# A change to a kernel

A Trainium2 kernel in raw Bass. Each change is traced through the code before it is run; then its result is given, and at the end why.

## The inputs

From the reference program:

~~~python
kernel_name = 'mk_pixart_resid_d4_seqx_r8_5deb8b'
~~~

The reference program's inputs, by name, type and shape:

~~~text
x: float32 [4, 512, 128]
ctx_1024: float32 [4, 77, 128]
condB_tau: float32 [4]
fside_BxS2_0: float32 [4, 77]
condB_pt: float32 [4]
_lenS2: int32 [4]
L0_xcond_Wq: float32 [128, 128]
L0_xcond_bq: float32 [128]
L0_xcond_Wk: float32 [128, 128]
L0_xcond_bk: float32 [128]
L0_xcond_Wv: float32 [128, 128]
L0_xcond_bv: float32 [128]
L0_xcond_Wo: float32 [128, 128]
L0_xcond_bo: float32 [128]
L0_ffn_router_w: float32 [128, 16]
L0_ffn_router_b: float32 [16]
L0_ffn_w1: float32 [16, 128, 256]
L0_ffn_b1: float32 [16, 256]
L0_ffn_w2: float32 [16, 256, 128]
L0_ffn_b2: float32 [16, 128]
L1_xcond_Wq: float32 [128, 128]
L1_xcond_bq: float32 [128]
L1_xcond_Wk: float32 [128, 128]
L1_xcond_bk: float32 [128]
L1_xcond_Wv: float32 [128, 128]
L1_xcond_bv: float32 [128]
L1_xcond_Wo: float32 [128, 128]
L1_xcond_bo: float32 [128]
L1_ffn_Wr: float32 [128, 8]
L1_ffn_br: float32 [8]
L1_ffn_W1: float32 [8, 128, 256]
L1_ffn_b1: float32 [8, 256]
L1_ffn_W2: float32 [8, 256, 128]
L1_ffn_b2: float32 [8, 128]
L2_xcond_W_a: float32 [128, 128]
L2_xcond_W_c: float32 [128, 256]
L2_ffn_in_proj_w: float32 [384, 128]
L2_ffn_in_proj_b: float32 [384]
L2_ffn_out_w: float32 [128, 128]
L2_ffn_out_b: float32 [128]
L2_ffn_ln1_g: float32 [128]
L2_ffn_ln1_b: float32 [128]
L2_ffn_router_w: float32 [8, 128]
L2_ffn_router_b: float32 [8]
L2_ffn_w1: float32 [8, 128, 128]
L2_ffn_b1: float32 [8, 128]
L2_ffn_w2: float32 [8, 128, 128]
L2_ffn_b2: float32 [8, 128]
L2_ffn_ln2_g: float32 [128]
L2_ffn_ln2_b: float32 [128]
L3_xcond_Wq: float32 [128, 128]
L3_xcond_bq: float32 [128]
L3_xcond_Wk: float32 [128, 128]
L3_xcond_bk: float32 [128]
L3_xcond_Wv: float32 [128, 128]
L3_xcond_bv: float32 [128]
L3_xcond_Wo: float32 [128, 128]
L3_xcond_bo: float32 [128]
L3_ffn_gate_w: float32 [16, 128]
L3_ffn_gate_bias: float32 [16]
L3_ffn_w1: float32 [16, 64, 128]
L3_ffn_w2: float32 [16, 128, 64]
L3_ffn_w3: float32 [16, 64, 128]
L3_ffn_ws1: float32 [64, 128]
L3_ffn_ws2: float32 [128, 64]
L3_ffn_ws3: float32 [64, 128]
~~~

## The kernel

This version passes the check below. Parts that the changes do not touch are left out, as marked.

~~~python
import functools
from contextlib import ExitStack
import numpy as np
import concourse.bass as bass
from concourse import mybir
from concourse.alu_op_type import AluOpType as ALU
F32 = mybir.dt.float32
BF16 = mybir.dt.bfloat16
U32 = mybir.dt.uint32
I32 = mybir.dt.int32
ACT = mybir.ActivationFunctionType
AX = mybir.AxisListType
P = 128
NB = 4
# ... lines 15 to 17 left out
SK = 77
CK = NB * SK
NH = 16
DK = P // NH
NG = 4
HPG = NH // NG
PAIRS = NH // 2
EPS = 1e-5
ATT_SCALE = float(np.float32(1.0) / np.sqrt(np.float32(DK)))
BIG = 1e30
POOL_FROM = 2
WINDOW, DEV_POW, MASKED = 16.0, 128.0, 1e9
PLACES = {
    0: {"M0": (0, 0, 0), "M1": (1, 0.7, 0), "M2": (2, 2, 0), "M3": (3, 3, 0), "MT": (5, 3, 7),
        "front": (1, 0, 3), "R": (2, 4, 5), "CT": (7, 6, 7), "Q": (2, 2, 3), "stats+": (0, 6, 0),
        "norm+": (0, 7, 0), "front+": (2, 0, 3), "stats": (1, 0, 0), "norm": (0, 1, 0)},
    2: {"M0": (0, 0, 0), "M1": (1, 1, 0), "M2": (2, 2, 0), "M3": (5, 5, 2), "MT": (7, 5, 7),
        "front": (1, 0, 2), "R": (2, 3, 3), "CT": (7, 6, 7), "Q": (2, 3, 3), "stats+": (2, 7, 2),
        "norm+": (0, 7, 0), "front+": (0, 0, 1), "stats": (0, 0, 0), "norm": (0, 1, 0)},
    5: {"front": (0, 0, 1), "R": (5, 5, 5), "CT": (7, 6, 7), "M0": (0, 0, 0), "M1": (1, 0, 0),
        "M2": (2, 1, 0), "M3": (4, 3, 1), "MT": (4, 3, 6), "Q": (2, 3, 3), "stats+": (0, 3, 0),
        "norm+": (0, 7, 0), "front+": (0, 0, 2)},
    6: {"M0": (0, 0, 0), "M1": (1, 1, 0), "M2": (2, 2, 0), "M3": (3, 3, 0), "MT": (6, 3, 7),
        "front": (2, 0, 3), "R": (3, 4, 4), "CT": (7, 6, 7), "Q": (2, 2, 3), "stats+": (0, 6, 0),
        "norm+": (0, 7, 0), "front+": (1, 0, 2), "stats": (0, 0, 0), "norm": (0, 1, 0)},
    7: {"front": (1, 1, 3), "R": (1, 3, 3), "CT": (7, 6, 8), "stats": (0, 0, 0), "norm": (0, 2, 0)},
}
ROUTED_PLACES = {
    1: {("stats", 0): (0, 7.1, 0)},
    2: {("norm", 0): (0, 0.5, 0), ("front", 0): (1.2, 0, 1.5), ("R", 0): (2.5, 2.5, 3), ("rank", 0): (3.5, 0, 0),
        ("slots", 0): (0, 3.5, 0), ("stats", 1): (0, 7.1, 0)},
    3: {("norm", 1): (0, 0.1, 0), ("front", 1): (0.5, 0, 1), ("R", 1): (1.5, 1.5, 2), ("rank", 1): (2.5, 0, 0),
        ("slots", 1): (0, 2.5, 0), ("stats", 2): (0, 3.2, 0), ("norm", 2): (0, 3.4, 0), ("ends", 0): (6.5, 3.6, 0),
        ("front", 2): (5.5, 0, 5.5), ("rows", 0): (0, 5.5, 0), ("values", 0): (0, 5.6, 0), ("R", 2): (7.2, 7.2, 7), ("rank", 2): (7.6, 0, 0),
        ("slots", 2): (0, 7.6, 0)},
}
FIRST_PLACES = [((0, 0, 0), "Q", 0, 1), ((0, 0.5, 0), "stats", 0, 3), ((1, 0, 1), "front", 0, 2), ((3, 3, 0), "M0", 0, 1),
# ... lines 55 to 62 stand in the diff
             ((7, 7, 7), "MT", 2, 2), ((0, 7.5, 0), "combine1", 1, 3), ((0, 7.5, 0), "stats", 2, 3)],
    (2, 2): [((0, 0, 0), "norm", 2, 3), ((2, 0, 2), "front", 2, 3),
             ((3, 3, 3), "Q", 2, 3), ((7, 7, 6), "M0", 2, 3), ((7, 7, 6), "M1", 2, 3), ((7, 7, 7), "M2", 2, 3),
             ((7, 7, 7), "M3", 2, 3), ((7, 7, 7), "MT", 2, 3)],
}
SORTED_PLACES = {
    2: {("stats", 0): (0, 3.2, 0), ("norm", 0): (0, 3.4, 0), ("front", 0): (5, 0, 5), ("stats", 1): (0, 6.1, 0)},
    3: {("norm", 1): (0, 0.1, 0), ("front", 1): (1, 0, 1), ("R", 0): (2, 2, 3),
        ("rank", 0): (3, 0, 0), ("slots", 0): (0, 3, 0), ("stats", 2): (0, 5.2, 0)},
}
EPILOGUE = {0: (3.5, 7, 7), (0, 3): (0.2, 3, 3), 2: (3.5, 5, 6), (2, 1): (0.9, 6, 6), (2, 2): (1.5, 5, 6), (2, 3): (0.5, 5, 5),
            6: (3.5, 7, 7), 7: (3.5, 8, 8)}
ATTN, ROUTED, SORTED, LOCAL, MHA, GLU = "attn", "routed", "sorted", "local", "mha", "glu"
LAYERS = [ATTN, ROUTED, ATTN, SORTED, LOCAL, MHA, ATTN, GLU]
NL = len(LAYERS)
ATTN_NO = {0: 0, 2: 1, 6: 2}
EXPERTS = {1: 16, 3: 8, 5: 8, 7: 16}
HIDDEN_CHUNKS = {1: 2, 3: 2, 5: 1}
GLU_PAIRS = 9
HALVES = 2
HT_TILES = NT // HALVES
SLOT_TILES = {3: HT_TILES + EXPERTS[3] - 1}
QUADS = {L: [range(t, min(t + TPB, n)) for t in range(0, n, TPB)] for L, n in SLOT_TILES.items()}
TOPK = 4
R_TILES = HT_TILES * TOPK + EXPERTS[1] - 1
R_REGION = HT_TILES * P + P
R_QUADS = [range(t, min(t + TPB, R_TILES)) for t in range(0, R_TILES, TPB)]
R_STEPS = HALVES * len(R_QUADS)
def r_quad(n):
    h, q = divmod(n, len(R_QUADS))
    return h, R_QUADS[q]
def r_rows(n):
    return 16 * sum(len(r_quad(m)[1]) for m in range(n % 4, n + 1, 4))
TABLE = {}
TABLE_N = 0
for _name, _n in (("below", 64), ("edges", 16), ("iota_16", 8)):
    TABLE[_name] = (TABLE_N, TABLE_N + _n)
# ... lines 100 to 149 left out
def build(nc, A, out):
    with ExitStack() as ctx:
# ... lines 152 to 184 left out
        stats = sb("stats", [P, TPB, 6])
# ... lines 186 to 402 left out
        def plan(u, engine):
            L, b = u
            todo = []
            which = ("pe", "dve", "act").index(engine)
            if u == (0, 0):
                return sorted([(at[which], *x) for at, *x in FIRST_PLACES], key=lambda x: x[0])
            if u in LATE_PLACES:
                todo = [(at[which], *x) for at, *x in LATE_PLACES[u]]
                if L + 1 < NL and LAYERS[L + 1] == SORTED:
                    todo += [(at[which], stage, L + 1, n) for (stage, n), at in SORTED_PLACES.get(b, {}).items()]
                todo.sort(key=lambda x: x[0])
                return todo
            v = following(u)
            if v:
                todo += [(stage, *v) for stage in (("M0", "M1", "M2", "M3", "MT") if LAYERS[v[0]] == ATTN
                                                   else ("front", "R", "CT") if LAYERS[v[0]] == MHA
                                                   else ("stats", "norm", "front", "R", "CT"))]
            v = ahead(u, 2)
            if v:
                todo += [(stage, *v) for stage in ("front", "Q")]
            v = ahead(u, 3)
            if v:
                todo += [("stats", *v), ("norm", *v)]
            todo = [(PLACES[L][x[0] + "+" * (x[0] in ("stats", "norm", "front") and LAYERS[x[1]] == ATTN)][which], *x)
                    for x in todo]
            if L + 1 < NL and LAYERS[L + 1] in (ROUTED, SORTED):
                places = ROUTED_PLACES if LAYERS[L + 1] == ROUTED else SORTED_PLACES
                todo += [(at[which], stage, L + 1, n) for (stage, n), at in places.get(b, {}).items()]
            todo.sort(key=lambda x: x[0])
            return todo
        BEFORE = ([(stage, 0, 0) for stage in ("keys", "stats", "blocks", "norm", "values", "front", "Q", "split", "M0", "M1")]
                  + [("stats", 0, 1)] + [(stage, 0, 0) for stage in ("M2", "M3", "MT")]
                  + [(stage, 0, 1) for stage in ("norm", "front")] + [("stats", 0, 2), ("norm", 0, 2)])
        norms = [("in", L, b) for stage, L, b in BEFORE if stage == "stats"]
        for L, b in units:
            if LAYERS[L] == SORTED:
                if b == 0:
                    norms += [("in", L, NB - 1)]
                continue
            if LAYERS[L] == ROUTED:
                if b == 0:
                    norms += [("in", L, NB - 1), ("in", L + 1, 0), ("in", L + 1, 1)]
                continue
            if LAYERS[L] == LOCAL:
                if b == 0:
                    norms += [("in", L, 0), ("in", L, 1), ("in", L, 2), ("in", L + 1, 0), ("in", L, 3), ("in", L + 1, 1),
                              ("in", L + 1, 2), ("in", L + 1, 3)]
                continue
            if LAYERS[L] == MHA and b == 0:
                norms += [("ln1", L, c) for c in range(NB)]
            norms += [("in", *v) for _, stage, *v in plan((L, b), "dve")
                      if stage == "stats"]
            if LAYERS[L] == MHA:
                norms.append(("ln2", L, b))
        n_in = {x[1:]: i + 1 for i, x in enumerate(x for x in norms if x[0] == "in")}
        QD = [nc.dram_tensor(f"q_parts{u}", (P, 3, SQ), BF16, kind="Internal").ap() for u in range(1, len(attn_units))]
        def t1_placed(eng, u):
            eng.wait_ge(s_t1[u], 16 * (12 if u < 1 else 3))
        def t2_placed(eng, u):
            eng.wait_ge(s_t2[u], 16 * (12 if u < 1 else 3))
        def q_parts_free(eng, u):
            if u < 1:
                t1_placed(eng, u)
                t2_placed(eng, u)
            else:
                eng.wait_ge(s_qd, 16 * u)
        def values_summed(eng, n):
            u, p = divmod(n, PAIRS)
            g = p // 2
            if g % 2:
                eng.wait_ge(*slots.is_made(("PV", *attn_units[u], g // 2)))
            else:
                eng.wait_ge(s_pv, 2 * u + g // 2 + 1)
        def glu_summed(eng, n):
            b, p = divmod(n, GLU_PAIRS)
            if p < GLU_PAIRS - 1:
                eng.wait_ge(s_yglu, (GLU_PAIRS - 1) * b + p + 1)
            else:
                eng.wait_ge(*slots.is_made(("Y", 7, b)))
        block = ctx.enter_context(nc.Block())
        @block.tensor
        def _(pe):
# ... lines 485 to 500 left out
            def front(L, b):
                turn(("T", L, b), XN[:, TPB * b:TPB * b + TPB, :], s_xn, n_in[L, b])
# ... lines 503 to 509 left out
            def values(a):
                k = start(("V", a), SMALL)
                for b in range(NB):
                    mm = pe.matmul(PS[0:SK, k, 128 * b:128 * b + 128], ctxT[:, SK * b:SK * b + SK],
                                   wattn[:, a, 2, :], start=True, stop=True)
                finish(("V", a), mm)
            def k_prep(a):
                keys(a)
                values(a)
            def project_q(L, b):
                have(("T", L, b))
                k = start(("Q", L, b), SMALL)
                finish(("Q", L, b), pe.matmul(PS[:, k, :], wattn[:, ATTN_NO[L], 0, :], XT[:, b, :],
                                              start=True, stop=True))
            def max_scores(L, b, i, groups=range(NG)):
                u = n_attn[L, b]
                if i == 0 and groups[0] == 0:
                    t1_placed(pe, u)
                    pe.wait_ge(s_ks1[ATTN_NO[L]], 16 * 12)
                    pe.wait_ge(s_drow, 16 * 3)
                    pe.wait_ge(s_pick, 2)
                for g in groups:
                    k = start(("M", L, b, i, g), SMALL)
                    o = PS[:, k, 0:HPG * SK].rearrange("p (h s) -> p h s", h=HPG)
                    finish(("M", L, b, i, g),
                           pe.matmul(o, T1[:, u % QS, g, 128 * i:128 * i + 128],
                                     KS1[:, HPG * g:HPG * g + HPG, SK * b:SK * b + SK], start=True, stop=True))
            def turn_max(L, b):
                u = n_attn[L, b]
                pe.wait_ge(s_nmx, u + 1)
                k = start(("MT", L, b), SMALL)
                for i in range(TPB):
                    mm = pe.transpose(PS[0:2 * NH, k, 128 * i:128 * i + 128], nmx2[:, u % 2, i, :], ident)
                finish(("MT", L, b), mm)
            def attn_unit(L, b, hook):
# ... lines 545 to 562 left out
                if u == 0:
                    project_q(0, 1)
                for p in range(PAIRS):
# ... lines 566 to 580 left out
                    if p == 0:
                        have(("MT", L, b))
# ... lines 583 to 721 left out
                    mm = pe.transpose(PS[0:1, k, 128 * x:128 * x + 128], r1[:, 1, x:x + 1], ident)
                finish(("TE", L, h), mm)
            r_regs = [pe.alloc_register(f"pe_expert{i}") for i in range(TPB)]
            def routed_turn(n):
                m = len(r_quad(n)[1])
                pe.wait_ge(s_rxs[n % 4], r_rows(n))
                k = start(("RX", n), SMALL)
                for i in range(m):
                    mm = pe.transpose(PS[:, k, 128 * i:128 * i + 128], RXS(n)[:, i, :], ident)
                finish(("RX", n), mm)
            def routed_hidden(n):
                have(("RX", n))
                pe.wait_ge(s_rw1, n + 1)
                k = start(("RH", n), WIDE)
                for i in range(len(r_quad(n)[1])):
                    for c in range(2):
                        a = 256 * i + 128 * c
                        mm = pe.matmul(PS[:, k + a // 512, a % 512:a % 512 + 128], RW1[n % 2][:, a:a + 128],
                                       RXT[:, n % 2, 128 * i:128 * i + 128], start=True, stop=True)
                finish(("RH", n), mm)
            def routed_values(n):
                h, some = r_quad(n)
                have(("RH", n))
                if some[0] == 0:
                    have(("TE", 1, h))
                regs = r_regs[0:len(some)]
                pe.reg_load(regs, r_row[0:1, h, 1, some[0]:some[-1] + 1])
                at = [pe.snap(r, min_val=0, max_val=(EXPERTS[1] - 1) * 256) for r in regs]
                k = start(("RY", n), ACC)
                for i in range(len(some)):
                    o = PS[:, k, 128 * i:128 * i + 128]
                    for c in range(2):
                        pe.matmul(o, RHT[:, n % 2, 256 * i + 128 * c:256 * i + 128 * c + 128],
                                  RW2_ALL[:, 128 * c:4096 - 128 + 128 * c][:, bass.ds(at[i], 128)], start=(c == 0), stop=False)
                    mm = pe.matmul(o, RSEL[:, bass.ds(at[i] // 2, 128)], RPB, start=False, stop=True)
                finish(("RY", n), mm)
# ... lines 758 to 764 stand in the diff
                    if n < R_STEPS:
                        routed_turn(n)
                    if 1 <= n <= R_STEPS:
                        routed_hidden(n - 1)
                    if n >= 2:
# ... lines 770 to 781 stand in the diff
                for b in (2 * h, 2 * h + 1):
                    have(("T", L, b))
                k = start(("R", L, h), SMALL)
                for i in range(HT_TILES):
                    b, t = 2 * h + i // TPB, i % TPB
                    mm = pe.matmul(PS[:, k, 8 * i:8 * i + 8], XT[:, b, 128 * t:128 * t + 128], rw[L],
                                   start=True, stop=True)
                finish(("R", L, h), mm)
            def sorted_rank(L, h):
                pe.wait_ge(s_sel, 1)
                pe.wait_ge(s_mask, h + 1)
                k = start(("P", L, h), SMALL)
                n = EXPERTS[L]
                for back in range(1, HT_TILES + 1):
                    pe.matmul(PS[:, k, n * back:n * (HT_TILES + 1)], ones, mask_of[:, 0:n * (HT_TILES + 1 - back)],
                              start=(back == 1), stop=False, skip_group_check=True)
                pe.matmul(PS[:, k, n:n * HT_TILES], upper, mask_of[:, n:n * HT_TILES], start=False, stop=False,
                          skip_group_check=True)
                finish(("P", L, h), pe.matmul(PS[:, k, 0:n], upper, mask_of[:, 0:n], start=False, stop=True,
                                              skip_group_check=True))
            expert_at = {}
            w1_rows = w1[3][:, :, :].rearrange("p e h -> p (e h)")
            w2_rows = [w2[3][:, :, :, :].rearrange("p e c d -> p (e c d)")[:, 128 * c:2048 - 128 + 128 * c] for c in range(2)]
            def sorted_turn(L, h, q):
                n = len(QUADS[L]) * h + q
                if q == 0:
                    pe.wait_ge(s_te, h + 1)
                for t in QUADS[L][q]:
                    expert_at[h, t] = pe.value_load(tile_expert[0:1, h, t:t + 1], min_val=0, max_val=(EXPERTS[L] - 1) * 256)
                pe.wait_ge(s_xs[n % 2], 16 * (n // 2 + 1))
                k = start(("XT", L, h, q), SMALL)
                for i in range(len(QUADS[L][q])):
                    mm = pe.transpose(PS[:, k, 128 * i:128 * i + 128], XS[:, n % 2, i, :], ident)
                finish(("XT", L, h, q), mm)
            def sorted_hidden(L, h, q):
                n = len(QUADS[L]) * h + q
                have(("XT", L, h, q))
# ... lines 819 to 845 left out
            def sorted_layer(L):
                turn_x, hidden, turn_h, values = (functools.partial(f, L) for f in (
# ... lines 848 to 859 left out
                values(0, 0)
# ... lines 861 to 865 left out
                values(0, 1)
                turn_h(0, 2)
                values(0, 2)
                turn_h(0, 3)
                values(0, 3)
# ... lines 871 to 878 left out
                values(1, 0)
# ... lines 880 to 884 left out
                values(1, 1)
# ... lines 886 to 888 left out
                values(1, 2)
                turn_h(1, 3)
                values(1, 3)
# ... lines 892 to 951 left out
            def stage_of(stage, L, b):
                if stage in ("stats", "norm", "blocks", "split", "slots", "rows", "combine0", "combine1") or (stage == "values" and LAYERS[L] == ROUTED):
# ... lines 954 to 961 left out
                elif stage == "values":
                    values(0)
# ... lines 964 to 969 left out
                elif stage == "Q" and (L, b) != (0, 1):
                    project_q(L, b)
                elif stage == "Q":
                    pass
                elif stage == "MT":
# ... lines 975 to 979 left out
                else:
                    max_scores(L, b, int(stage[1]))
            for x in BEFORE:
                stage_of(*x)
            for n, (L, b) in enumerate(units):
# ... lines 985 to 993 left out
                def hook(step, early=False):
                    if prev and step == end[1] and L == 6 and not early:
                        attn_out(*prev)
                    for at, stage, *v in todo:
                        if int(at) != step:
                            continue
                        if (LAYERS[L] == ATTN and stage[0] == "M" and stage != "MT"
                                and not ((L, b) in LATE_PLACES and step == PAIRS - 1)):
                            max_scores(*v, int(stage[1]), range(NG // 2) if early else range(NG // 2, NG))
# ... lines 1003 to 1012 left out
        def _(dve):
# ... lines 1014 to 1028 left out
            def norm_stats(which, L, b, src):
                n = norms.index((which, L, b))
                if n >= 1:
                    dve.wait_ge(s_stat, n)
                for i in range(TPB):
                    ins = dve.bn_stats(stats[:, i, :], src[:, i, :])
                link(ins)
                for i in range(TPB):
                    ins = dve.bn_aggr(mv[:, n % 2, i, :], stats[:, i, :])
                ins.then_inc(s_stat, 1)
            def norm_apply(which, L, b, src, dst):
                n = norms.index((which, L, b))
# ... lines 1041 to 1049 left out
            def norm_scaled(which, L, b, src, mid, gain, added, dst):
                n = norms.index((which, L, b))
# ... lines 1052 to 1065 left out
            def front_apply(L, b):
                norm_apply("in", L, b, tiles(X, b), tiles(XN, b))
            def front(L, b):
                front_stats(L, b)
                front_apply(L, b)
# ... lines 1071 to 1094 left out
            def values(a):
                k = made(("V", a))
                dve.wait_ge(s_pool0, 3)
                v = PS[0:SK, k, :].rearrange("s (b h d) -> s b h d", b=NB, h=NH)
                bias = row(f"bv{a}", SK).rearrange("s (h d) -> s h d", h=NH)
                for half in range(2):
                    for sub in range(2):
                        hs = slice(8 * half + 4 * sub, 8 * half + 4 * sub + 4)
                        c0 = 16 * half + 8 * sub
                        for b in range(NB):
                            ins = dve.tensor_tensor(V2[:, b, hs, c0:c0 + DK], v[:, b, hs, :], bias[:, hs, :], ALU.add)
                read(("V", a), ins)
                settled(("V", a))
                dve.engine_nop().then_inc(s_v2, 1)
            def k_prep(a):
                keys(a)
                values(a)
            def split_q(L, b):
                u = n_attn[L, b]
                q = qparts
                settled(("Q", L, b))
                if u:
                    dve.wait_ge(s_q3, u)
                    q_parts_free(dve, u - 1)
                link(dve.tensor_tensor(qr[:, :], qf[:, :], q[:, 0, :], ALU.subtract))
                link(dve.tensor_copy(q[:, 1, :], qr[:, :]))
                dve.tensor_tensor(q[:, 2, :], qr[:, :], q[:, 1, :], ALU.subtract).then_inc(s_q3, 1)
            def max_scores(L, b, i):
                u = n_attn[L, b]
                if u >= 1 and i == 0:
                    dve.wait_ge(s_nmx, u)
                for g in range(NG):
                    job = ("M", L, b, i, g)
                    k = made(job)
                    read(job, dve.tensor_reduce(nmx[:, u % 2, i, HPG * g:HPG * g + HPG],
                                                PS[:, k, 0:HPG * SK].rearrange("p (h s) -> p h s", h=HPG),
                                                AX.X, ALU.max, negate=True))
# ... lines 1132 to 1167 left out
            def top(values, n=16):
                for i in range(TPB):
                    ins = dve.max(v8[:, i, :], values[:, i, 0:n])
                link(ins)
                for i in range(TPB):
                    ins = dve.max_index(i8[:, i, :], v8[:, i, :], values[:, i, 0:n])
# ... lines 1174 to 1350 left out
                at = [dve.snap(r, min_val=0, max_val=(EXPERTS[1] - 1) * 256) for r in regs]
                for i in range(len(some)):
                    ins = dve.tensor_copy(RW1[n % 2][:, 256 * i:256 * i + 256], RW1_ALL[:, bass.ds(at[i], 256)])
                ins.then_inc(s_rw1, 1)
            def routed_values(n):
                k = made(("RY", n))
                if n >= 2:
                    dve.wait_ge(s_rys[n % 2], 16 * (n // 2))
                m = len(r_quad(n)[1])
                read(("RY", n), dve.tensor_copy(RYS[:, n % 2, 0:m, :], PS[:, k, 0:128 * m].rearrange("p (i d) -> p i d", i=m)))
            def routed_combine(L, b, pair):
                dve.wait_ge(s_rga[2 * b + pair], 16 * 2 * TOPK)
                for k in range(TOPK):
                    for i in (2 * pair, 2 * pair + 1):
                        t = TPB * b + i
                        ins = dve.scalar_tensor_tensor(X[:, t, :], r_gathered[k // 2][:, TPB * (b % 2) + i, k % 2, :],
                                                       r_weight[:, 2, b, TOPK * i + k:TOPK * i + k + 1], X[:, t, :], ALU.mult, ALU.add)
                    if k < TOPK - 1:
                        link(ins)
                ins.then_inc(s_rcmb, 1)
                dve.wait_ge(s_rcmb, 2 * b + pair + 1)
            def routed_layer(L):
                prev = (L - 1, NB - 1)
                dve.wait_ge(s_w[f"m{L}"], 16 * 2)
                join_heads(*prev)
                divide_heads(*prev)
                for n in range(2):
                    routed_first_weights(n)
                add_out(*prev)
                front_stats(L, NB - 1)
                def weights():
                    for b in range(NB):
                        routed_weights(L, b)
                def second_of(b):
                    routed_combine(L, b, 1)
                    front_stats(L + 1, b)
# ... lines 1387 to 1395 stand in the diff
                    if n >= 3:
# ... lines 1397 to 1408 stand in the diff
                k = made(("R", L, h))
                small = r16[:, :, :, :].rearrange("p a b c -> p (a b c)")
                z, eq, at = (small[:, 64 * x:64 * x + 64].rearrange("p (i e) -> p i e", i=HT_TILES) for x in range(3))
                best, first = (v8[:, 0:2, :] if x == 0 else v8[:, 2:4, :] for x in range(2))
                best, first = best.rearrange("p a b -> p (a b)")[:, 0:8], first.rearrange("p a b -> p (a b)")[:, 0:8]
                read(("R", L, h), dve.tensor_tensor(z, PS[:, k, 0:64].rearrange("p (i e) -> p i e", i=HT_TILES),
                                                    over(row(f"rb{L}"), HT_TILES), ALU.add))
                settled(("R", L, h))
                link(dve.tensor_reduce(best, z, AX.X, ALU.max))
                link(dve.tensor_tensor(eq, z, spread(best, E), ALU.is_equal))
                if h == 0:
                    dve.wait_ge(s_tab, 16 * 3)
                link(dve.tensor_tensor(at, eq, over(tab("iota_16"), HT_TILES), ALU.mult))
                link(dve.tensor_reduce(first, at, AX.X, ALU.min))
                dve.tensor_tensor(mask_of[:, :].rearrange("p (i e) -> p i e", i=HT_TILES), over(tab("iota_16"), HT_TILES),
                                  spread(first, E), ALU.is_equal).then_inc(s_mask, 1)
                arg = C[:, 0:4, :].rearrange("p a b -> p (a b)").rearrange("p (i e) -> p i e", i=HT_TILES)
                dve.tensor_tensor(arg, z, spread(best, E), ALU.subtract).then_inc(s_sw, 1)
            def sorted_slots(L, h):
                E = EXPERTS[L]
                k = made(("P", L, h))
                small = oh[:, :, :, :].rearrange("p a b c -> p (a b c)")
                over_edge, under = (small[:, 64 * x:64 * x + 64].rearrange("p (e j) -> p e j", e=E) for x in range(2))
                ended = small[0:1, 128:128 + 8 * SLOT_TILES[L]].rearrange("p (j e) -> p j e", e=E)
                few = r1[:, :, :].rearrange("p a b -> p (a b)")
                tiles_of, base = few[:, 0:8], few[:, 8:16]
                ends, expert = if8[:, 0:1, :].rearrange("p a b -> p (a b)"), if8[0:1, 2:4, :].rearrange("p a b -> p (a b)")
                pos = r16[:, 3, :, :].rearrange("p a b -> p (a b)").rearrange("p (i e) -> p i e", i=HT_TILES)
                rank = PS[:, k, 0:E * (HT_TILES + 1)].rearrange("p (i e) -> p i e", e=E)
                link(dve.tensor_tensor(over_edge, spread(rank[:, HT_TILES, :], HT_TILES), over(tab("edges")[:, 0:HT_TILES], E), ALU.is_gt))
                link(dve.tensor_reduce(tiles_of, over_edge, AX.X, ALU.add))
                link(dve.tensor_tensor(under, over(tiles_of, E), tab("below").rearrange("p (e f) -> p e f", e=E), ALU.mult))
                link(dve.tensor_reduce(base, under, AX.X, ALU.add))
                read(("P", L, h), dve.tensor_tensor(pos, rank[:, 0:HT_TILES, :], over(base, HT_TILES), ALU.add))
                link(dve.scalar_tensor_tensor(ends, tiles_of, 128.0, base, ALU.mult, ALU.add))
                settled(("P", L, h))
# ... lines 1445 to 1479 left out
            def sorted_layer(L):
                prev = (L - 1, NB - 1)
                copy_h, values = functools.partial(sorted_copy, L), functools.partial(sorted_values, L)
                join_heads(*prev)
                divide_heads(*prev)
                front_apply(L, 2)
# ... lines 1486 to 1489 left out
                front_apply(L, NB - 1)
                values(0, 0)
# ... lines 1492 to 1494 left out
                values(0, 1)
                copy_h(0, 2)
                values(0, 2)
                copy_h(0, 3)
                values(0, 3)
# ... lines 1500 to 1506 left out
                front_apply(L + 1, 0)
                front_stats(L + 1, 1)
                copy_h(1, 1)
                front_apply(L + 1, 1)
                values(1, 0)
                copy_h(1, 2)
                values(1, 1)
# ... lines 1514 to 1516 left out
                values(1, 2)
                local_probs(L + 1, 0)
                local_probs(L + 1, 1)
                values(1, 3)
# ... lines 1521 to 1579 left out
            def local_layer(L):
# ... lines 1581 to 1583 left out
                front_apply(L, 2)
                sorted_add(L - 1, 1, range(TPB, 2 * TPB))
                front_stats(L, 3)
                front_apply(L + 1, 0)
                front_apply(L, 3)
# ... lines 1589 to 1592 left out
                front_apply(L + 1, 1)
# ... lines 1594 to 1598 left out
                front_apply(L + 1, 2)
                front_apply(L + 1, 3)
# ... lines 1601 to 1668 left out
            def stage_of(stage, L, b):
                if stage == "stats":
                    front_stats(L, b)
                elif stage == "norm":
                    front_apply(L, b)
# ... lines 1674 to 1681 left out
                elif stage == "values" and LAYERS[L] == ROUTED:
                    routed_value_slots(L, b)
                elif stage in ("combine0", "combine1"):
                    routed_combine(L, b, int(stage[-1]))
# ... lines 1686 to 1694 left out
                elif stage == "values":
                    values(0)
# ... lines 1697 to 1703 left out
                elif stage == "split" or (stage == "Q" and (L, b) != (0, 0)):
                    split_q(L, b)
                elif stage == "Q":
                    pass
                elif stage == "MT":
# ... lines 1709 to 1712 left out
                elif stage != "CT":
                    max_scores(L, b, int(stage[1]))
# ... lines 1715 to 1759 left out
        def _(act):
# ... lines 1761 to 1768 left out
            def front(L, b):
                move(("T", L, b), XT[:, b, :], lambda k: PS[:, k, :])
            def make_q(L, b):
                u = n_attn[L, b]
                k = made(("Q", L, b))
                act.wait_ge(s_tau, 1)
                if u:
                    act.wait_ge(s_q3, u)
                    q_parts_free(act, u - 1)
                scale, bias = tscale[:, 0, b:b + 1], tscale[:, 1 + ATTN_NO[L], b:b + 1]
                nc.scalar.activation(qf[:, :], PS[:, k, :], ACT.Identity, bias=bias, scale=scale)
                read(("Q", L, b), nc.scalar.activation(qparts[:, 0, :], PS[:, k, :], ACT.Identity, bias=bias, scale=scale))
            def place_max(L, b):
                u = n_attn[L, b]
                k = made(("MT", L, b))
                nc.scalar.copy(T2[96:128, u % QS, 0, :], PS[0:2 * NH, k, :]).then_inc(s_mx, 1)
                read(("MT", L, b), nc.scalar.copy(T2[96:128, u % QS, 1:NG, :],
# ... lines 1786 to 1856 left out
                w = 128 * len(r_quad(n)[1])
                if n >= 2:
                    act.wait_ge(*slots.is_made(("RH", n - 2)))
                move(("RX", n), RXT[:, n % 2, 0:w], lambda k: PS[:, k, 0:w])
            def routed_hidden(n):
                h, some = r_quad(n)
                k = made(("RH", n))
                if some[0] == 0:
                    act.wait_ge(*slots.is_read(("TE", 1, h)))
                if n >= 2:
                    act.wait_ge(*slots.is_made(("RY", n - 2)))
                regs = r_regs[0:len(some)]
                act.reg_load(regs, r_row[0:1, h, 1, some[0]:some[-1] + 1])
                at = [act.snap(r, min_val=0, max_val=(EXPERTS[1] - 1) * 256) for r in regs]
                first = COLS["b1_1"][0]
                for i in range(len(some)):
                    for c in range(2):
                        a = 256 * i + 128 * c
                        ins = nc.scalar.activation(RHT[:, n % 2, a:a + 128], PS[:, k + a // 512, a % 512:a % 512 + 128], ACT.Gelu,
                                                   bias=cols[:, first + c:first + 31 + c][:, bass.ds(at[i] // 128, 1)])
                read(("RH", n), ins)
            def routed_store(n):
                h, some = r_quad(n)
                m = len(some)
                act.wait_ge(*slots.is_read(("RY", n)))
                act.dma_start(RYD[h][P * some[0]:P * some[0] + P * m, :].rearrange("(t p) d -> p t d", p=P), RYS[:, n % 2, 0:m, :]
                             ).then_inc(s_rys[n % 2], 16)
            def routed_layer(L):
                more = {1: lambda: front(L, NB - 1), 3: lambda: routed_exps(L, NB - 1), 21: lambda: front(L + 1, 0),
                        22: lambda: make_q(L + 1, 0)}
                for n in range(R_STEPS + 3):
                    if n < R_STEPS:
                        routed_turn(n)
                    if 1 <= n <= R_STEPS:
                        routed_hidden(n - 1)
                    if n >= 3:
# ... lines 1893 to 1900 stand in the diff
                c = C[:, :, :].rearrange("p a b -> p (a b)")
                nc.scalar.activation(c[:, 64:128], c[:, 0:64], ACT.Exp).then_inc(s_se, 1)
            def sorted_turn(L, h, q):
                n = len(QUADS[L]) * h + q
                w = 128 * len(QUADS[L][q])
                if n >= 2:
                    act.wait_ge(*slots.is_made(("SH", L, (n - 2) // len(QUADS[L]), (n - 2) % len(QUADS[L]))))
                move(("XT", L, h, q), XST[:, n % 2, 0:w], lambda k: PS[:, k, 0:w])
            def sorted_hidden(L, h, q):
                n = len(QUADS[L]) * h + q
                w = 256 * len(QUADS[L][q])
                k = made(("SH", L, h, q))
                if n >= 2:
                    act.wait_ge(*slots.is_made(("HT", L, (n - 2) // len(QUADS[L]), (n - 2) % len(QUADS[L]))))
                read(("SH", L, h, q), nc.scalar.activation(HSg[:, n % 2, 0:w], PS[:, k:k + 2, :].rearrange("p a b -> p (a b)")[:, 0:w],
                                                           ACT.Relu))
            def sorted_layer(L):
                turn_x, hidden = functools.partial(sorted_turn, L), functools.partial(sorted_hidden, L)
                turn_x(0, 0)
                hidden(0, 0)
                turn_x(0, 1)
                hidden(0, 1)
                front(L, 2)
                turn_x(0, 2)
                front(L, 3)
                hidden(0, 2)
                turn_x(0, 3)
                hidden(0, 3)
                sorted_exps(L, 1)
                gauss()
                turn_x(1, 0)
                hidden(1, 0)
                turn_x(1, 1)
                hidden(1, 1)
                turn_x(1, 2)
                hidden(1, 2)
# ... lines 1937 to 1977 left out
            def stage_of(stage, L, b):
# ... lines 1979 to 1982 left out
                elif stage == "Q":
                    make_q(L, b)
                elif stage == "MT":
# ... lines 1986 to 1996 left out
            for x in BEFORE:
                stage_of(*x)
                if x[0] == "Q":
# ... lines 2000 to 2004 left out
            for n, (L, b) in enumerate(units):
                if b == 0 and L:
                    if LAYERS[L - 1] == ATTN:
                        values_summed(act, PAIRS * n_attn[L - 1, NB - 1] + PAIRS - 1)
                    elif LAYERS[L - 1] == ROUTED:
                        act.wait_ge(*slots.is_made(("RY", R_STEPS - 1)))
                        for r in range(2):
                            act.wait_ge(s_rys[r], 16 * (R_STEPS // 2))
# ... lines 2013 to 2033 left out
        def _(pool):
# ... lines 2035 to 2080 left out
            def routed_gather(b, some):
                if some[0] == 0:
                    h = b // 2
                    if b % 2 == 0:
                        for r in range(2):
                            pool.wait_ge(s_rys[r], 16 * len(R_QUADS) // 2 * (h + 1))
                    pool.wait_ge(s_rsloty, b + 1)
                    if b >= 2:
                        pool.wait_ge(s_rcmb, 2 * (b - 1))
                for x in some:
                    i, k = TPB * (b % 2) + x // TOPK, x % TOPK
                    pool.indirect_dma_start(r_gathered[k // 2][:, i, k % 2, :], None, RYD[b // 2],
                                            bass.IndirectOffsetOnAxis(ap=r_slot_y[:, b, x:x + 1], axis=0)).then_inc(s_rga[2 * b + x // 8], 16)
# ... lines 2094 to 2099 left out
                                   const("iota16")[:, 0:8].unsqueeze(2).to_broadcast([P, 8, P]), const("row32"), None, ALU.is_equal)
                pool.tensor_copy(PB, bias_in).then_inc(s_rpool, 1)
                pool.wait_ge(s_rpool, 5)
                pool.tensor_tensor(bias_rest, bias_in, PB, ALU.subtract).then_inc(s_rpool, 1)
                pool.wait_ge(s_rpool, 6)
                pool.tensor_copy(PB[32:64, :], bias_rest[32:64, :])
                pool.tensor_copy(PB[64:128, :], bias_rest[64:128, :]).then_inc(s_rpool, 1)
                pool.wait_ge(s_rpool, 7)
                pool.tensor_tensor(bias_rest[64:128, :], bias_rest[64:128, :], PB[64:128, :], ALU.subtract).then_inc(s_rpool, 1)
                pool.wait_ge(s_rpool, 8)
                pool.tensor_copy(PB[64:128, :], bias_rest[64:128, :]).then_inc(s_sel, 1)
                pool.wait_ge(s_sel, 1)
            def scatter(h):
                pool.wait_ge(s_slot, h + 1)
                pool.wait_ge(s_xz, 16 * HALVES)
                for i in range(HT_TILES):
                    pool.indirect_dma_start(XD[h], bass.IndirectOffsetOnAxis(ap=slot_of[:, h, i:i + 1], axis=0),
                                            XN[:, HT_TILES * h + i, :], None).then_inc(s_sc[h], 16)
            def gather(h):
                last = len(QUADS[3]) * (h + 1) - 1
                for r in range(2):
                    pool.wait_ge(s_ys[r], 16 * ((last - r) // 2 + 1))
                for i in range(HT_TILES):
                    pool.indirect_dma_start(XN[:, HT_TILES * h + i, :], None, YD[h],
                                            bass.IndirectOffsetOnAxis(ap=slot_of[:, h, i:i + 1], axis=0)).then_inc(s_ga[2 * h + i // TPB], 16)
            for n, (which, L, b) in enumerate(norms):
                if (which, L, b) == ("in", 0, 3):
                    routed_tables()
                if (which, L, b) == ("in", 1, 1):
                    routed_scatter(0, range(0, 7))
                if (which, L, b) == ("in", 1, 2):
                    routed_scatter(0, range(7, 16))
                    routed_scatter(1, range(0, 4))
                if (which, L, b) == ("in", 1, 3):
                    routed_scatter(1, range(4, 16))
                    routed_scatter(2, range(0, 7))
                if (which, L, b) == ("in", 2, 0):
# ... lines 2137 to 2145 stand in the diff
                if (which, L, b) == ("in", 2, 3):
                    routed_gather(3, range(6, 16))
                    for x in range(4, 8):
                        pool.wait_ge(s_rga[x], 16 * 2 * TOPK)
                    sorted_tables()
                if (which, L, b) == ("in", 3, 2):
                    scatter(0)
                if (which, L, b) == ("in", 4, 0):
                    scatter(1)
                    gather(0)
                if (which, L, b) == ("in", 4, 2):
                    gather(1)
                if (which, L, b) == ("ln1", 5, 0):
                    for t in range(NB):
                        pool.wait_ge(*slots.is_made(("T", L, t)))
                        x = XN[:, TPB * t:TPB * t + TPB, :]
                        pool.tensor_tensor(x, x, row("out_b").unsqueeze(1).to_broadcast([P, TPB, P]), ALU.add).then_inc(s_ob, 1)
                    for j in range(TPB - 1):
                        weighted_values(j)
                pool.wait_ge(s_stat, n + 1)
                pool.tensor_scalar(vare[:, n % 2, :], mv[:, n % 2, :, 1], EPS, None, ALU.add).then_inc(s_vare, 1)
                pool.wait_ge(s_vare, n + 1)
                pool.tensor_tensor(rstd[:, n % 2, :], vare[:, n % 2, :], mhalf[:, :], ALU.pow).then_inc(s_rstd, 1)
                if which == "in" and LAYERS[L] == ATTN:
                    pool.wait_ge(s_xn, n_in[L, b])
                    x = X[:, TPB * b:TPB * b + TPB, :]
                    bo = row(f"bo{ATTN_NO[L]}").unsqueeze(1).to_broadcast([P, TPB, P])
                    pool.tensor_tensor(x, x, bo, ALU.add).then_inc(s_bo, 1)
        @block.sync
        def _(sp):
            xd = A["x"].rearrange("(t p) d -> p t d", p=P)
            sp.dma_start(drow[:, 0, :], A["delta"]).then_inc(s_dl, 16)
            sp.dma_start(ctxT[:, :], A["ctxT"]).then_inc(s_kw, 16)
            sp.dma_start(wattn[:, 0, :, :], A["wattn"][:, 0]).then_inc(s_kw, 16)
            sp.dma_start(consts[:, :], A["consts"]).then_inc(s_c, 16)
            sp.dma_start(cols[:, :], A["cols"]).then_inc(s_c, 16)
# ... lines 2182 to 2263 left out
            for n in range(R_STEPS + 2):
                if 5 <= n < 9:
                    routed_clear(1, range(TPB * (n - 5), TPB * (n - 5) + TPB))
                if n + 3 < R_STEPS:
# ... lines 2268 to 2270 left out
                if n == R_STEPS:
# ... lines 2272 to 2346 left out
    for L in (0, 1, 3):
# ... lines 2348 to 2352 left out
    for L, n, k1, k2, kb in ((1, 0, "w1", "w2", "b2"), (3, 1, "W1", "W2", "b2")):
# ... lines 2354 to 2398 left out
~~~

## The check

Each version is built for the chip and then run in the instruction-level simulator with its race detector on. The run must end, and the outputs must be finite and agree with the reference within bounds. A version can fail by a data race, a semaphore race, a deadlock, NaN or inf, wrong values, a read of memory that it has not written, or a refusal by the build. The simulator fills memory that was never written with NaN and refuses most reads of bytes that still belong to an earlier tile. The race detector takes semaphore waits and drains, with what follows from them, as order. Queue order serves between TensorE's matmuls and transposes, except in the row-tile case below; on another engine it does not order a compute instruction's write after an earlier compute instruction's read, whatever the distance. It also counts as data races, when nothing orders them, two engines on one PSUM bank and 32-partition quadrant, reads included; two matmuls from different row tiles of one tiling mode into one bank and quadrant; and two Pool instructions in which different Q7 cores both read or both write the same 16 partitions, the cores being counted from each operand's start partition. A wait on an engine's compute instruction covers its earlier compute instructions. Most reads of SBUF or PSUM bytes last written under another tensor's name are refused, padding included.

## Change 1, to the kernel above

~~~diff
--- before.py
+++ after.py
@@ -55,8 +55,9 @@
                 ((4, 4, 0), "M1", 0, 1), ((2, 2.5, 2), "Q", 0, 2), ((5, 5, 0), "M2", 0, 1), ((6, 6, 0), "M3", 0, 1),
                 ((7, 6.5, 7), "MT", 0, 1), ((0, 7, 0), "norm", 0, 3)]
 LATE_PLACES = {
-    (2, 0): [((0, 0, 0), "M0", 2, 1), ((1, 1, 0), "M1", 2, 1), ((2, 2, 0), "M2", 2, 1), ((5, 5, 2), "M3", 2, 1),
-             ((7, 5, 7), "MT", 2, 1), ((0, 4.5, 0), "combine0", 1, 2)],
+    (2, 0): [((0, 0, 0), "combine1", 1, 1), ((0, 0.2, 0), "stats", 2, 1), ((0, 0.8, 0), "norm", 2, 1), ((1, 0, 1), "front", 2, 1),
+             ((2, 2.5, 2), "Q", 2, 1), ((4, 4, 0), "M0", 2, 1), ((5, 5, 0), "M1", 2, 1), ((0, 5.5, 0), "combine0", 1, 2),
+             ((6, 6, 0), "M2", 2, 1), ((7, 7, 2), "M3", 2, 1), ((7, 7, 7), "MT", 2, 1)],
     (2, 1): [((0, 0.4, 0), "combine1", 1, 2), ((0, 0.6, 0), "stats", 2, 2),
              ((0, 0.8, 0), "norm", 2, 2), ((4, 0, 4), "front", 2, 2), ((5, 5.5, 5), "Q", 2, 2), ((0, 6.6, 0), "combine0", 1, 3),
              ((7, 7, 7), "M0", 2, 2), ((7, 7, 7), "M1", 2, 2), ((7, 7, 7), "M2", 2, 2), ((7, 7, 7), "M3", 2, 2),
@@ -758,7 +759,8 @@
             def routed_layer(L):
                 more = {1: lambda: front(L, NB - 1), 2: lambda: route(L, NB - 1),
                         3: lambda: routed_rank(L, NB - 1), 6: lambda: routed_turn_ends(L, 1), 9: lambda: keys(1),
-                        10: lambda: values(1), 21: lambda: front(L + 1, 0), 22: lambda: project_q(L + 1, 0)}
+                        10: lambda: values(1), 21: lambda: front(L + 1, 0), 22: lambda: project_q(L + 1, 0),
+                        24: lambda: max_scores(L + 1, 0, 0)}
                 pe.wait_ge(s_w[f"m{L}"], 16 * 2)
                 attn_out(L - 1, NB - 1)
                 for n in range(R_STEPS + 2):
@@ -770,12 +772,8 @@
                         routed_values(n - 2)
                     if n in more:
                         more[n]()
-                    if n == R_STEPS + 1:
-                        max_scores(L + 1, 0, 0)
-                front(L + 1, 1)
                 for i in range(1, TPB):
                     max_scores(L + 1, 0, i)
-                project_q(L + 1, 1)
                 turn_max(L + 1, 0)
             def sorted_route(L, h):
                 k = None
@@ -1387,9 +1385,9 @@
                 more = {1: lambda: front_apply(L, NB - 1), 2: lambda: routed_route(L, NB - 1),
                         3: lambda: routed_slots(L, NB - 1), 5: lambda: routed_ends(L, 1),
                         7: lambda: (routed_value_slots(L, 1), routed_rows(L, 1)), 8: weights, 9: lambda: keys(1),
-                        10: lambda: values(1), 17: lambda: routed_combine(L, 0, 0), 20: lambda: second_of(0),
-                        21: lambda: front_apply(L + 1, 0), 23: lambda: split_q(L + 1, 0), 24: lambda: routed_combine(L, 1, 0),
-                        25: lambda: second_of(1)}
+                        10: lambda: values(1), 17: lambda: routed_combine(L, 0, 0), 19: lambda: second_of(0),
+                        20: lambda: front_apply(L + 1, 0), 22: lambda: split_q(L + 1, 0), 24: lambda: routed_combine(L, 1, 0),
+                        25: lambda: max_scores(L + 1, 0, 0)}
                 for n in range(1, R_STEPS + 3):
                     if 2 <= n + 1 < R_STEPS:
                         routed_first_weights(n + 1)
@@ -1397,12 +1395,8 @@
                         routed_values(n - 3)
                     if n in more:
                         more[n]()
-                    if n == R_STEPS + 1:
-                        max_scores(L + 1, 0, 0)
-                front_apply(L + 1, 1)
                 for i in range(1, TPB):
                     max_scores(L + 1, 0, i)
-                split_q(L + 1, 1)
                 max_parts(L + 1, 0)
             def sorted_route(L, h):
                 E = EXPERTS[L]
@@ -1893,8 +1887,6 @@
                         routed_store(n - 3)
                     if n in more:
                         more[n]()
-                front(L + 1, 1)
-                make_q(L + 1, 1)
                 place_max(L + 1, 0)
             def sorted_exps(L, h):
                 act.wait_ge(s_sw, h + 1)
@@ -2137,9 +2129,9 @@
                     routed_scatter(2, range(7, 16))
                     routed_scatter(3, range(0, 16))
                     routed_gather(0, range(0, 16))
-                    routed_gather(1, range(0, 4))
+                    routed_gather(1, range(0, 2))
                 if (which, L, b) == ("in", 2, 1):
-                    routed_gather(1, range(4, 16))
+                    routed_gather(1, range(2, 16))
                 if (which, L, b) == ("in", 2, 2):
                     routed_gather(2, range(0, 16))
                     routed_gather(3, range(0, 6))
~~~

### Trace

1. The diff by hunk.
 - LATE_PLACES (2,0): now lists combine1(1,1), stats, norm, front and Q of (2,1), then M0..MT and combine0(1,2). Touches X, XN, XT, T1/T2 and s_stat, s_xn, s_rcmb.
 - PE `routed_layer`: front(2,1) and project_q(2,1) are removed; max_scores(2,0,0) moves to `more[24]`.
 - DVE `routed_layer`: second_of(0) goes from 20 to 19, front_apply(2,0) from 21 to 20, split_q(2,0) from 23 to 22; second_of(1), front_apply(2,1) and split_q(2,1) are removed; max_scores(2,0,0) goes to 25.
 - ACT `routed_layer`: front(2,1) and make_q(2,1) are removed.
 - Pool: routed_gather(1) is split at 2 instead of 4 between entries ("in",2,0) and ("in",2,1).

2. Who runs the work of (2,1) now. Removed on DVE: `25: lambda: second_of(1)` (routed_combine(1,1,1) and front_stats(2,1)), `front_apply(L + 1, 1)` and `split_q(L + 1, 1)`. Added in plan (2,0), by DVE key: combine1 at 0, stats at 0.2, norm at 0.8, Q at 2.5. Each is run once. PE has front at 1 and Q at 2, ACT has front at 1 and Q at 2.5 truncated by column to its own 2. No step of the work is lost on any engine.

3. The combine order. `routed_combine` ends with `dve.wait_ge(s_rcmb, 2 * b + pair + 1)`. The calls are (0,0) at 17, (0,1) at 19, (1,0) at 24, (1,1) first in unit (2,0), then (2,0) at 5.5. The counts run 1, 2, 3, 4, 5, in step with the waits. Closed by that order.

4. The Pool gathers. For b = 1 there are 16 DMAs, x = 0..15; s_rga[2] takes x 0..7 and s_rga[3] takes x 8..15, 8 × 16 = 128 each, equal to `16 * 2 * TOPK`. The split at 2 puts x = 0,1 at the entry ("in",2,0) and 2..15 at ("in",2,1). `if some[0] == 0` covers the waits in the first piece. One trip through each entry gives the right counts. The question left is whether each entry is visited exactly once, which depends on `norms`.

5. How `norms` is built. The diff has no hunk there. For the routed layer it holds `norms += [("in", L, NB - 1), ("in", L + 1, 0), ("in", L + 1, 1)]`, that is ("in",1,3), ("in",2,0), ("in",2,1). Layer 2 is ATTN, so unit (2,0) reaches `norms += [("in", *v) for _, stage, *v in plan((L, b), "dve") if stage == "stats"]`. In `plan`, `if u in LATE_PLACES` returns the list of (2,0), which now holds `"stats", 2, 1`. Before the change that list had no "stats". SORTED_PLACES has no key 0, so nothing else is added. Therefore ("in",2,1) is appended a second time.

6. Numbers. By the printed places the list is: 0..3 for (0,0)..(0,3); 4..6 for (1,0)..(1,2) from ROUTED_PLACES; 7 = (1,3); 8 = (2,0); 9 = (2,1); 10 = (2,1) again; 11 = (2,2). The helper `ahead` is left out, so the absolute numbers could shift, but the relative ones do not. `norms.index` gives the first, 9, for (2,1). `n_in` is a dict comprehension, where the later key wins: n_in[2,1] = 11, n_in[2,0] = 9, n_in[2,2] = 12.

7. DVE at (2,1). `norm_stats` has n = 9, waits s_stat >= 9 (met after (2,0)) and raises it to 10. `norm_apply` then writes XN; the body is left out, but n_in counts the "in" norms that raise s_xn, so this one brings s_xn to 10, the tenth. Does anything raise it to 11 before (2,2)? DVE has only one norm of (2,1) in its list, so no.

8. PE at (2,1). `front` is `turn(("T", L, b), XN..., s_xn, n_in[L, b])`, so it waits for s_xn >= 11. Only the norm of (2,2) could supply the eleventh increment. That stands in plan (2,1) at 0.8, after all of unit (2,0) on DVE.

9. Can DVE get there? In unit (2,0) DVE must do Q(2,1), where `settled(("Q", 2, 1))` needs ACT's read of a PSUM slot that PE fills in project_q, and project_q does `have(("T", 2, 1))`, after the stalled front. M0 of (2,1) likewise waits in `made`. DVE stops inside unit (2,0), and s_xn stays at 10. PE waits on DVE and DVE on PE.

10. The other engines confirm it independently. Pool at entry 9 performs its rstd, then, as LAYERS[2] is ATTN, `pool.wait_ge(s_xn, n_in[L, b])` with 11: it stops too. So the second visit, entry 10, which would issue routed_gather(1, range(2, 16)) again into `r_gathered`, is never reached, and no repeated write follows from it. Even if DVE got to stats of (2,2), n = 11 makes it wait s_stat >= 11, while only 10 increments come before it.

11. The remaining moves. In PE's loop R_STEPS + 2 trips must include 24: R_TILES = 8·4 + 15 = 47 if HT_TILES is 8 (TPB 4, two batches), giving 12 quads per half and R_STEPS = 24, trips 0..25. DVE's range reaches 26, so key 25 runs. PE's max_scores at 24 issues after project_q at 22, and DVE's split_q at 22 precedes its max_scores at 25. ACT keeps make_q(2,0) at 22. No circular wait appears there. PSUM slot order is kept by `slots`, whose code is left out, so it is not judged.

12. Weighing. The duplicate entry in `norms` makes PE and Pool wait for an eleventh s_xn increment that DVE can give only after both have moved. This holds on every schedule and comes before any value is stored. No possible earlier race stands in the printed lines. The forecast is that the run never ends: a deadlock in unit (2,0).

Verdict before the run: it deadlocks (chance of passing: 3 in 100).

### Result

The version deadlocked.

~~~text
DeadlockException: Deadlock detected!
simulate(): machine quiescent with 7 timeline(s) still parked — deadlock:
  Core 0: DVE waits for ACT, ACT waits for PE, PE waits for DVE.
  Core 0: DVE is stuck at I-8575 (EventSemaphore, just before kernel.py:1117): read_small0 (Sem108) is 71 and must be >= 72. ACT I-12945 (Activation, kernel.py:1774) would add 1, but comes 6 instructions after I-12936, where ACT is stuck; 131 more instructions would add to it.
  Core 0: ACT is stuck at I-12936 (TensorCopy, kernel.py:1762): made_small1 (Sem103) is 70 and must be >= 71. PE I-3590 (Matmult, kernel.py:500) would add 1, but comes 4 instructions after I-3586, where PE is stuck; 131 more instructions would add to it.
  Core 0: PE is stuck at I-3586 (EventSemaphore, just before kernel.py:500): normed_ready (Sem133) is 10 and must be >= 11. DVE I-8665 (TensorScalarPtr, kernel.py:1042) would add 1, but comes 58 instructions after I-8575, where DVE is stuck; 21 more instructions would add to it.
  Core 0: PL is stuck at I-14010 (TensorTensor, kernel.py:2165): normed_ready (Sem133) is 10 and must be >= 11. DVE I-8665 (TensorScalarPtr, kernel.py:1042) would add 1, but comes 58 instructions after I-8575, where DVE is stuck; 21 more instructions would add to it.
  Core 0: SP is stuck at I-15521 (DMACopy, kernel.py:2196): q_parts_ready (Sem147) is 5 and must be >= 6. DVE I-8580 (TensorTensor, kernel.py:1119) would add 1, but comes 3 instructions after I-8575, where DVE is stuck; 6 more instructions would add to it.
~~~

## Trying a fix

Steps 5 to 10 found this fault. PE at kernel.py:500 and Pool at kernel.py:2165 both need `normed_ready` (Sem133) >= 11 while it is 10. A repair must leave one `("in", 2, 1)` in `norms`, at unit (2, 0), where DVE now runs its stats; the routed branch's copy is stale.

~~~diff
--- before.py
+++ after.py
@@ -443,5 +443,5 @@
             if LAYERS[L] == ROUTED:
                 if b == 0:
-                    norms += [("in", L, NB - 1), ("in", L + 1, 0), ("in", L + 1, 1)]
+                    norms += [("in", L, NB - 1), ("in", L + 1, 0)]
                 continue
             if LAYERS[L] == LOCAL:
~~~

`n_in[2, 1]` becomes 10, which the norm of (2, 1) supplies, and (2, 2) keeps index 10 with `s_stat >= 10` met. Pool visits (2, 1) once, issues `routed_gather(1, range(2, 16))`, and reaches `routed_gather(2, ...)` before DVE's `combine0` of (1, 2) needs it. What remains is a second fault in the new places of unit (2, 0): PSUM slot order or a reused buffer in left-out lines. The printed counts agree, so a pass is likely. Chance of passing: 85 in 100.

The patched version passed the check.

The pass confirms the count: PE and Pool get past unit (2, 0), and no second fault showed; the patched version was not run on a chip. The patch cures the fault, adds no wait, and gives up no part of the change. One phrase of the forecast is false: "(2, 2) keeps index 10". By step 6 its index in the failing version was 11, and the patch returns it to 10.

## Why change 1 failed

The deciding rule is in the code: a semaphore wait needs increments that add up to the value it names, and `n_in` takes the later of two equal entries. Before the change the hand-written entry was the only one, because `LATE_PLACES[(2, 0)]` had no "stats". A chip would hang too; the Trainium skill's page on hangs names unsatisfiable semaphore waits as a cause. Not run there.

The trace in hindsight. The forecast of a deadlock was right, by the right cause. Steps 5 and 6 decided it. The message bears out the waits of steps 7 to 9 and Pool's stop in step 10.

Two phrases are false. Step 2 says ACT has "Q at 2.5 truncated by column to its own 2"; in `((2, 2.5, 2), "Q", 2, 1)` 2.5 is DVE's place and ACT's is plainly 2. Step 12 says the stall "comes before any value is stored"; `routed_store` has already written RYD.

Step 6's absolute positions rested on the left-out `ahead`, step 7 on the left-out body of `norm_apply`, and step 11 on the left-out definitions of TPB and NT, from which `HT_TILES = NT // HALVES` follows. The reported 10 and 11 settle the first two.

To carry over. When a stage moves from hand-written code into a schedule table, check every list derived from that table for an entry that was also written by hand, and compare the wait counts numbered from it with the increments really issued.
